# A change to a kernel

A Trainium2 kernel in Tile for eight cores. Each change is traced through the code before it is run; then its result is given, and at the end why.

## The inputs

From the reference program:

~~~python
kernel_name = 'mk_adj_resnorm_d4_adj_512_b93380'
~~~

The reference program's inputs, by name, type and shape, before any split over the cores:

~~~text
x: bfloat16 [2708, 512]
adj: bfloat16 [2708, 2708]
L0_gnn_W: bfloat16 [512, 512]
L0_gnn_b: bfloat16 [512]
L1_gnn_W_Q: bfloat16 [512, 512]
L1_gnn_W_K: bfloat16 [512, 512]
L1_gnn_W_V: bfloat16 [512, 512]
L2_gnn_Wq: bfloat16 [512, 512]
L2_gnn_bq: bfloat16 [512]
L2_gnn_Wk: bfloat16 [512, 512]
L2_gnn_bk: bfloat16 [512]
L2_gnn_Wv: bfloat16 [512, 512]
L2_gnn_bv: bfloat16 [512]
L3_gnn_W: bfloat16 [512, 512]
L3_gnn_b: bfloat16 [512]
~~~

## The kernel

This version passes the check below. Lines that stand in the diff are not repeated here, as marked.

~~~python
import math
from concourse import mybir
import concourse.bass as bass
from concourse.masks import make_identity
F32 = mybir.dt.float32
BF = mybir.dt.bfloat16
HF = mybir.dt.float16
ALU = mybir.AluOpType
ACTF = mybir.ActivationFunctionType
AX = mybir.AxisListType
N = 2708
D = 512
R = 8
L = 339
W = (128, 128, 83)
O = (0, 128, 256)
T = 3
W2 = W[2]
W2L = N - (R - 1) * L - O[2]
REM = N - 2 * R * 128
KU = (R, R, -(-REM // 128))
KT = sum(KU)
KBASE = (0, R, 2 * R)
KL = REM - (KU[2] - 1) * 128
CB = (0, R * 128, 2 * R * 128)
CW = (R * 128, R * 128, REM)
SL = D // R
ISQ = 1.0 / math.sqrt(D)
GROUPS = [list(range(8))]
MESH = ("core_a", "core_b", "hbm")
def input_shard_spec():
    return {
        "L0_gnn_W": (MESH, None),
        "L1_gnn_W_K": (MESH, None),
        "L2_gnn_Wk": (None, MESH),
        "L2_gnn_Wv": (MESH, None),
    }
def rows(k):
    return KL if k == KT - 1 else 128
def kernel(tc, ins, outs):
    nc = tc.nc
    adj, x, out = ins["adj"], ins["x"], outs[0]
    pid = nc.sync.partition_id()
    with (
        tc.sbuf_pool(name="cst", bufs=1) as cst,
        tc.sbuf_pool(name="big", bufs=1) as big,
        tc.sbuf_pool(name="wk", bufs=3) as wk,
        tc.tile_pool(name="dram", bufs=1, space=bass.MemoryType.DRAM) as dram,
        tc.psum_pool(name="tp", bufs=2) as tpp,
        tc.psum_pool(name="acc", bufs=2) as accp,
        tc.psum_pool(name="sps", bufs=4) as sp,
        tc.manual_schedule(),
    ):
        nc.scalar.preload_act_table_set("natural_log_exp_and_others")
        def load_w(key, name, tag):
            pool, bufs = (big, 3) if tag == "PT" else (cst, 1)
# ... lines 57 to 66 stand in the diff
            nc.sync.dma_start(out=A[:, t, :], in_=adj[bass.ds(row0 + O[t], 128), :])
        nc.sync.dma_start(out=A[0:W2L, 2, :], in_=adj[bass.ds(row0 + O[2], W2L), :])
        row4 = nc.s_assert_within(row0 + (O[2] + W2L) - 4 * (pid // 7), 0, N - (W2 - W2L),
# ... lines 70 to 77 stand in the diff
            r0, r1 = (0, 4) if h == 0 else (4, 7)
            nc.sync.dma_start(out=X[u][:, r0:r1, :], in_=xr[O[u]:O[u] + 128, r0:r1, :])
            if h == 1:
# ... lines 81 to 99 stand in the diff
            for i, key in enumerate(("L0_gnn_b", "L2_gnn_bv", "L3_gnn_b")):
                nc.sync.dma_start(out=bb[:, i, :], in_=ins[key].rearrange("(o d) -> o d", o=1).to_broadcast([128, D]))
        idb = cst.tile([128, 128], BF, name="idb")
        make_identity(nc, idb[:])
        idh = cst.tile([128, 128], HF, name="idh")
        nc.gpsimd.tensor_copy(idh[:], idb[:])
        idf = cst.tile([128, 128], F32, name="idf")
        nc.gpsimd.tensor_copy(idf[:], idb[:])
        ones = cst.tile([1, 128], BF, name="ones")
        nc.vector.memset(ones[:], 1.0)
        onesf = cst.tile([1, 128], F32, name="onesf")
        nc.vector.memset(onesf[:], 1.0)
# ... lines 112 to 118 stand in the diff
        nc.vector.memset(dg[:], 1.0)
        def spread(dst, src, pattern):
            with tc.collective(replica_groups=GROUPS, shared_outs=[dst], sems=1) as cc:
                inc = cc.remote_dma_broadcast_einops(dst, src, remote_sem=cc.sems[0], repeat=pattern)
                cc.wait_inc(cc.sems[0], inc, acquire=[dst])
# ... lines 124 to 130 stand in the diff
            n = SPLIT if t == 2 else N
            nc.vector.tensor_scalar(out=junk[0:w, 0:n], in0=A[0:w, t, 0:n], scalar1=1.0, scalar2=0.0, op0=ALU.mult,
                                    op1=ALU.add, accum_out=dg[0:w, t, 0:1])
            if n < N:
                nc.scalar.activation(junk[0:w, n:N], A[0:w, t, n:N], ACTF.Copy, accum_out=dg[0:w, t, 1:2])
                nc.vector.tensor_tensor(out=dg[0:w, t, 0:1], in0=dg[0:w, t, 0:1], in1=dg[0:w, t, 1:2], op=ALU.add)
        def pack_rest(t):
            w = W[t]
            nc.gpsimd.tensor_copy(Ar[0:w, t, 0:7 * W2].rearrange("p (r f) -> p r f", r=7),
                                  A[0:w, t, 0:7 * L].rearrange("p (r l) -> p r l", r=7)[:, :, O[2]:L])
            nc.gpsimd.tensor_copy(Ar[0:w, t, 7 * W2:REM], A[0:w, t, 7 * L + O[2]:N])
        def transpose_a(t, u, cp):
            w = W[t]
            ps = tpp.tile([128, R, 128], BF, name="tpA", tag="tp")
            for j in range(KU[u]):
                k = KBASE[u] + j
                m = rows(k)
                src = A[0:w, t, j * L + O[u]:j * L + O[u] + m] if u < 2 else Ar[0:w, t, j * 128:j * 128 + m]
                nc.tensor.transpose(ps[0:m, j, 0:w], src, idb[0:w, 0:w])
            full = KU[u] - (u == 2)
# ... lines 151 to 181 stand in the diff
        nc.sync.dma_start(out=disr[0:KL, KU[2] - 1:KU[2]],
# ... lines 183 to 197 stand in the diff
        for c in range(4):
            ps = accp.tile([128, D], BF, name="tpW", tag="acc")
# ... lines 200 to 217 stand in the diff
            for c in range(4):
                nc.vector.tensor_scalar(out=qb[:, c, :], in0=idb[:], scalar1=0.0, scalar2=qs[:, c:c + 1],
                                        op0=ALU.mult, op1=ALU.add)
        def g1_product():
            g["p"] = accp.tile([128, 4, SL], F32, name="gps", tag="acc")
            for m in range(4):
                for c in range(4):
                    nc.tensor.matmul(g["p"][:, m, :], lhsT=wqt[:, c, m * 128:(m + 1) * 128], rhs=wkt[:, c, :],
                                     start=(c == 0), stop=False)
                for c in range(4):
                    nc.tensor.matmul(g["p"][:, m, :], lhsT=qb[:, c, :], rhs=wkt[:, c, :], start=False, stop=(c == 3))
            nc.vector.tensor_reduce(out=gm[:, 0:1], in_=g["p"][:], op=ALU.max, axis=AX.XY, apply_absolute_value=True)
        def g1_max():
            g["m"] = accp.tile([128, 128], F32, name="mps", tag="acc")
            nc.tensor.matmul(g["m"][0:1, :], lhsT=gm[:, 0:1], rhs=idf[:], start=True, stop=True)
            nc.vector.tensor_reduce(out=gx[:], in_=g["m"][0:1, :], op=ALU.max, axis=AX.X)
            nc.vector.tensor_scalar(out=gx[:], in0=gx[:], scalar1=1e-30, scalar2=None, op0=ALU.max)
        def g1_scale():
# ... lines 236 to 243 stand in the diff
        def scale_x(k0, k1):
            for k in range(k0, k1):
                u = 0 if k < R else 1 if k < 2 * R else 2
                j, m = k - KBASE[u], rows(k)
                s = disg[0:m, j, u:u + 1] if u < 2 else disr[0:m, j:j + 1]
                nc.vector.tensor_scalar(out=X[u][0:m, j, :], in0=X[u][0:m, j, :], scalar1=s, scalar2=None,
                                        op0=ALU.mult)
        def xk(k, c):
            u = 0 if k < R else 1 if k < 2 * R else 2
            return X[u][0:rows(k), k - KBASE[u], c * 128:(c + 1) * 128]
        hps = [sp.tile([128, 256], F32, name="hps", tag="s") for c in range(4)]
        def hidden(k0, k1):
            for k in range(k0, k1):
                for c in range(4):
                    nc.tensor.matmul(hps[c][:], lhsT=xk(k, c), rhs=AT[0:rows(k), k, 0:256],
                                     start=(k == 0), stop=(k == KT - 1))
        scale_x(0, 4)
        hidden(0, 4)
        g1_mean()
        scale_x(4, 8)
        g1_product()
        scale_x(8, 10)
        hidden(4, 7)
        g1_max()
        scale_x(10, 12)
        hidden(7, 10)
        g1_scale()
        scale_x(12, KT)
        hidden(10, KT)
        res = []
        for t in range(T):
            r = wk.tile([128, D], F32, name="res")
            nc.vector.tensor_tensor(out=r[0:W[t], :], in0=xl[0:W[t], t, :], in1=bb[0:W[t], 0, :], op=ALU.add)
            res.append(r)
# ... lines 278 to 296 stand in the diff
            w = W[t]
            wp = w + w % 2
            ps = tpp.tile([128, 4, wp], HF, name="tpX", tag="tp")
            for c in range(4):
                nc.tensor.transpose(ps[:, c, 0:w], xs[layer][t][0:w, c * 128:(c + 1) * 128], idh[0:w, 0:w])
            ht = wk.tile([128, 4, w], HF, name="ht", tag=f"ht{t}", bufs=2)
            nc.scalar.copy(ht[:], ps[:, :, 0:w])
            hts[layer][t] = ht
        def project(ht, t, w):
            ps = accp.tile([128, D], F32, name="pj", tag="acc")
            for c in range(4):
                nc.tensor.matmul(ps[0:W[t], :], lhsT=ht[:, c, :], rhs=w(c), start=(c == 0), stop=(c == 3))
            return ps
        Hs, Vs, tts, vls = {}, {}, {}, {}
        def send_h(layer, u):
            H = big.tile([128, R, 4, W[u]], HF, name=f"H{layer}{u}", tag=f"H{u}")
            Hs[layer, u] = H
            spread(H[:], hts[layer][u][:], "R p c f -> S p R c f")
        def send_v(layer, u):
            if layer not in Vs:
                Vs[layer] = [big.tile([128, KU[i], D], BF, name=f"V{layer}{i}", tag=f"{'H' if layer == 3 else 'V'}{i}")
                             for i in range(T)]
            V, vl = Vs[layer], vls[layer, u]
            if u < 2:
                spread(V[u][:], vl[:], "R p f -> S p R f")
                return
            vd = dram.tile([R * W2, D], BF, name="vd")
            spread(vd[:], vl[0:W2, :], "R p f -> S (R p) f")
            n = (KU[2] - 1) * 128
            nc.sync.dma_start(out=V[2][:, 0:KU[2] - 1, :], in_=vd[0:n, :].rearrange("(k p) d -> p k d", p=128))
            nc.sync.dma_start(out=V[2][0:KL, KU[2] - 1, :], in_=vd[n:REM, :])
        G1 = cst.tile([128, 4, R, SL], HF, name="G1")
        G2 = cst.tile([128, 4, R, SL], BF, name="G2")
        crow = cst.tile([1, R, SL], BF, name="crow")
        packg = cst.tile([128, R, 9, SL], BF, name="packg")
        def left(layer, t):
            w, ht = W[t], hts[layer][t]
            ps = accp.tile([128, 4, w], F32, name="tt", tag="acc")
            for c in range(4):
                for k in range(4):
                    gk = (G1 if layer == 1 else G2)[:, k, 2 * c:2 * c + 2, :]
                    nc.tensor.matmul(ps[:, c, :], lhsT=gk, rhs=ht[:, k, :], start=(k == 0),
                                     stop=(k == 3 and layer == 1))
                if layer == 2:
                    nc.tensor.matmul(ps[:, c, :], lhsT=crow[:, 2 * c:2 * c + 2, :], rhs=ones[:, 0:w],
                                     start=False, stop=True)
            tt = wk.tile([128, 4, w], HF if layer == 1 else BF, name="tt", tag=f"tt{t}", bufs=1)
            nc.vector.tensor_scalar(out=tt[:], in0=ps[:], scalar1=1.0 if layer == 1 else ISQ / 2, scalar2=None,
                                    op0=ALU.mult)
            tts[layer, t] = tt
        def values(layer, t):
            w = W[t]
            ps = project(hts[layer][t], t, (lambda c: wv[:, c, :]) if layer == 1 else (lambda c: packg[:, :, c, :]))
            vl = wk.tile([128, D], BF, name="vl")
            if layer == 1:
                nc.scalar.copy(vl[0:w, :], ps[0:w, :])
            else:
                nc.vector.tensor_tensor(out=vl[0:w, :], in0=ps[0:w, :], in1=bb[0:w, 1, :], op=ALU.add)
            vls[layer, t] = vl
        def end0(t):
# ... lines 357 to 396 stand in the diff
            for c in range(4):
# ... lines 398 to 421 stand in the diff
                self.Pt = [wk.tile([128, N], BF, name="Pt") for t in range(T)]
                self.mx = [wk.tile([128, 6], F32, name="mx") for t in range(T)]
                self.nm = [wk.tile([128, T], F32, name="nm") for t in range(T)]
                self.sm = [wk.tile([128, T], F32, name="sm") for t in range(T)]
                self.fs = [wk.tile([128, T], F32, name="f") for t in range(T)]
                self.rss = [wk.tile([128, 5], F32, name="ss") for t in range(T)]
                self.PT = {}
            def scores(self, u, t):
                layer, w = self.layer, W[t]
                H, Pt, mx, nm, sm, fs = Hs[layer, u], self.Pt[t], self.mx[t], self.nm[t], self.sm[t], self.fs[t]
                S = big.tile([128, R * 128], F32, name="S", bufs=3)
                for g in range(2):
                    ps = sp.tile([128, 4, W[u]], F32, name="sps", tag="s")
                    for c in range(4):
                        nc.tensor.matmul(ps[0:w, :, :], lhsT=tts[layer, t][:, c, :], rhs=H[:, 4 * g:4 * g + 4, c, :],
                                         start=(c == 0), stop=(c == 3))
                    if u < 2:
                        src = ps[0:w, :, :]
                        if g == 0:
                            av = A[0:w, t, 0:4 * L].rearrange("p (r l) -> p r l", r=4)[:, :, O[u]:O[u] + 128]
                        else:
                            av = A[0:w, t, O[u] + 4 * L - 211:O[u] + 4 * L - 211 + 4 * L].rearrange(
                                "p (r l) -> p r l", r=4)[:, :, 211:L]
                        sv = S[0:w, g * 512:g * 512 + 512].rearrange("p (r f) -> p r f", r=4)
                    else:
                        c0 = g * 4 * W2
                        c1 = min(c0 + 4 * W2, REM)
                        src = ps[0:w, :, :].rearrange("p r f -> p (r f)")[:, 0:c1 - c0]
                        av = Ar[0:w, t, c0:c1]
                        sv = S[0:w, c0:c1]
                    nc.vector.tensor_tensor_reduce(
                        out=sv, in0=src, in1=av, scale=1.0 if layer == 1 else 2.0, scalar=-3.0e38,
# ... lines 454 to 462 stand in the diff
                                     scale=sc1[0:w, :] if layer == 1 else 1.0, accum_out=sm[0:w, u:u + 1])
            def rescale(self, t):
                w = W[t]
                for v in range(T - 1):
                    p = self.Pt[t][0:w, CB[v]:CB[v] + CW[v]]
                    nc.vector.tensor_scalar(out=p, in0=p, scalar1=self.fs[t][0:w, v:v + 1], scalar2=None, op0=ALU.mult)
            def total(self, t):
                w, ss = W[t], self.rss[t]
                nc.vector.tensor_tensor_reduce(out=ss[0:w, 0:T], in0=self.sm[t][0:w, :], in1=self.fs[t][0:w, :],
                                               scale=1.0, scalar=0.0, op0=ALU.mult, op1=ALU.add,
                                               accum_out=ss[0:w, 3:4])
                nc.vector.reciprocal(ss[0:w, 4:5], ss[0:w, 3:4])
            def transpose_p(self, t, u):
                w = W[t]
                if u == 0:
                    self.PT[t] = big.tile([128, KT, w], BF, name="PT", bufs=3)
                PT = self.PT[t]
                ps = tpp.tile([128, R, w + w % 2], BF, name="tpP", tag="tp")
                for j in range(KU[u]):
                    k = KBASE[u] + j
                    m = rows(k)
                    nc.tensor.transpose(ps[0:m, j, 0:w], self.Pt[t][0:w, k * 128:k * 128 + m], idb[0:w, 0:w])
                full = KU[u] - (u == 2)
                cp = act if u == 1 else dve
                cp(PT[:, KBASE[u]:KBASE[u] + full, :], ps[:, 0:full, 0:w])
                if u == 2:
                    act(PT[0:KL, KT - 1, :], ps[0:KL, full, 0:w])
            def apply(self, t, hooks):
                layer, w, V = self.layer, W[t], Vs[self.layer]
                pv = accp.tile([128, D], F32, name="pv", tag="acc")
                for k in range(KT):
                    u = 0 if k < R else 1 if k < 2 * R else 2
                    nc.tensor.matmul(pv[0:w, :], lhsT=self.PT[t][0:rows(k), k, :],
# ... lines 496 to 517 stand in the diff
                self.apply(1, {3: [lambda: tp(2, 1)], 7: [lambda: tp(2, 2), lambda: self.total(2)],
                               14: [lambda: transpose_x(nl, 0)], 17: [lambda: after(0)]})
                self.apply(2, {13: [lambda: transpose_x(nl, 1)], 16: [lambda: after(1)]})
        left(1, 0)
        values(1, 0)
        left(1, 1)
        values(1, 1)
        transpose_x(1, 2)
        send_h(1, 2)
        crp = accp.tile([128, SL], F32, name="crp", tag="acc")
        for c in range(4):
            nc.tensor.matmul(crp[0:1, :], lhsT=bqt[:, c:c + 1], rhs=wk2s[:, c, :], start=(c == 0), stop=(c == 3))
        act(pack[0:1, 8, :], crp[0:1, :])
        at = Attention(1)
        at.scores(0, 0)
        left(1, 2)
        values(1, 2)
        for u in range(T):
            send_v(1, u)
# ... lines 537 to 551 stand in the diff
        values(2, 0)
        left(2, 1)
        transpose_x(2, 2)
        send_h(2, 2)
        values(2, 1)
        at = Attention(2)
        at.scores(0, 0)
        at.scores(0, 1)
        left(2, 2)
        values(2, 2)
        for u in range(T):
            send_v(2, u)
        at.scores(1, 0)
        at.scores(1, 1)
        at.scores(0, 2)
        at.scores(2, 0)
# ... lines 568 to 591 stand in the diff
                                 rhs=V[u][0:rows(k), j, :], start=(k == 0), stop=(k == KT - 1))
        pool3(0, 0)
        transpose_x(3, 2)
# ... lines 595 to 615 stand in the diff
            base = (R - 1) * L + O[t]
            nc.sync.dma_start(out=out[base:base + w, :], in_=Og[t][0:w, R - 1, :])
~~~

## The check

Each version is built for the chip and then run in the instruction-level simulator with its race detector on. The run must end, and the outputs must be finite and agree with the reference within bounds. A version can fail by a data race, a semaphore race, a deadlock, NaN or inf, wrong values, a read of memory that it has not written, or a refusal by the build. The simulator fills memory that was never written with NaN and refuses most reads of bytes that still belong to an earlier tile. Tile gives a tile its slot at its first write; tiles of one tag take their slots in the order in which the code first writes them, while other ready work may be reordered; a deadlock over slots is found when the kernel is built.

## Change 1, to the kernel above

~~~diff
--- before.py
+++ after.py
@@ -57,10 +57,12 @@
             w = pool.tile([128, 4, D], BF, name=name, tag=tag, bufs=bufs)
             nc.sync.dma_start(out=w[:], in_=ins[key].rearrange("(c p) d -> p c d", p=128))
             return w
-        def load_s(key, name):
+        def load_s(eng, key, name):
             w = cst.tile([SL, D], BF, name=name)
-            nc.sync.dma_start(out=w[:], in_=ins[key][:, :])
+            eng.dma_start(out=w[:], in_=ins[key][:, :])
             return w
+        w0s = load_s(nc.scalar, "L0_gnn_W", "w0s")
+        wks = load_s(nc.scalar, "L1_gnn_W_K", "wks")
         A = big.tile([128, T, N], BF, name="A")
         row0 = pid * L
         for t in range(2):
@@ -70,8 +72,6 @@
                                   skip_runtime_bounds_check_because="core 7 is moved back by 4 rows")
         nc.sync.dma_start(out=A[W2L:W2, 2, :], in_=adj[bass.ds(row4, W2 - W2L), :])
         wq = load_w("L1_gnn_W_Q", "wq", "r0")
-        wks = load_s("L1_gnn_W_K", "wks")
-        w0s = load_s("L0_gnn_W", "w0s")
         X = [big.tile([128, KU[u], D], BF, name=f"X{u}", tag=f"V{u}") for u in range(T)]
         xr = x[0:R * L - L, :].rearrange("(r l) d -> l r d", l=L)
         def load_x(u, h):
@@ -81,19 +81,22 @@
                 b = 7 * L + O[u]
                 nc.sync.dma_start(out=X[u][:, 7, :], in_=x[b:b + 128, :])
         load_x(0, 0)
-        load_x(0, 1)
-        load_x(1, 0)
-        load_x(1, 1)
-        for r in range(R):
-            src, n, dst = r * L + O[2], (W2L if r == R - 1 else W2), r * W2
-            while n:
-                k, p = divmod(dst, 128)
-                m = min(n, 128 - p)
-                nc.sync.dma_start(out=X[2][p:p + m, k, :], in_=x[src:src + m, :])
-                src, dst, n = src + m, dst + m, n - m
         xl = big.tile([128, T, D], BF, name="xl")
         bb = cst.tile([128, 3, D], BF, name="bb")
+        def load_more(dis):
+            gate = dram.tile([1, T], F32, name="gate")
+            nc.sync.dma_start(out=gate[:], in_=dis[0:1, :])
+            load_x(0, 1)
+            load_x(1, 0)
+            load_x(1, 1)
         def load_rest():
+            for r in range(R):
+                src, n, dst = r * L + O[2], (W2L if r == R - 1 else W2), r * W2
+                while n:
+                    k, p = divmod(dst, 128)
+                    m = min(n, 128 - p)
+                    nc.sync.dma_start(out=X[2][p:p + m, k, :], in_=x[src:src + m, :])
+                    src, dst, n = src + m, dst + m, n - m
             nc.sync.dma_start(out=xl[:, 0:2, :], in_=x[bass.ds(row0, 256), :].rearrange("(t p) d -> p t d", p=128))
             nc.sync.dma_start(out=xl[0:W2L, 2, :], in_=x[bass.ds(row0 + O[2], W2L), :])
             nc.sync.dma_start(out=xl[W2L:W2, 2, :], in_=x[bass.ds(row4, W2 - W2L), :])
@@ -112,7 +115,8 @@
         eps = cst.tile([128, 2], F32, name="eps")
         nc.vector.memset(eps[:, 0:1], 1e-5)
         nc.vector.memset(eps[:, 1:2], 1e-8)
-        pack1 = cst.tile([128, 8 * SL + 2], BF, name="pack1")
+        w0t = cst.tile([128, 4, SL], BF, name="w0t")
+        pack1 = cst.tile([128, 2 * SL + 1], F32, name="pack1")
         pack = cst.tile([128, 9, SL], BF, name="pack")
         nc.vector.memset(pack[:, 8, :], 0.0)
         dg = cst.tile([128, T, 2], F32, name="dg")
@@ -124,7 +128,7 @@
         dve, act = nc.vector.tensor_copy, nc.scalar.copy
         Ar = big.tile([128, T, REM], BF, name="Ar")
         AT = big.tile([128, KT, L], BF, name="AT")
-        SPLIT = 1700
+        SPLIT = 1900
         def degree(t):
             w = W[t]
             junk = wk.tile([128, N], BF, name="junk", tag="Pt")
@@ -151,31 +155,41 @@
             cp(AT[:, KBASE[u]:KBASE[u] + full, O[t]:O[t] + w], ps[:, 0:full, 0:w])
             if u == 2:
                 cp(AT[0:KL, KT - 1, O[t]:O[t] + w], ps[0:KL, full, 0:w])
-        degree(0)
-        pack_rest(0)
-        transpose_a(0, 0, dve)
-        transpose_a(0, 1, act)
-        transpose_a(0, 2, act)
-        degree(1)
-        pack_rest(1)
-        transpose_a(1, 0, act)
-        transpose_a(1, 1, dve)
-        degree(2)
-        pack_rest(2)
+        def transpose_s(src, dst):
+            ps = accp.tile([128, 4, SL], BF, name="tpS", tag="acc")
+            for c in range(4):
+                nc.tensor.transpose(ps[:, c, :], src[:, c * 128:(c + 1) * 128], idb[0:SL, 0:SL])
+            nc.scalar.copy(dst, ps[:])
         dis = cst.tile([128, T], F32, name="dis")
         lnd = cst.tile([128, T], F32, name="lnd")
-        nc.scalar.activation(lnd[:], dg[:, :, 0], ACTF.Ln, bias=eps[:, 1:2])
-        nc.scalar.activation(dis[:], lnd[:], ACTF.Exp, scale=-0.5)
         disg = cst.tile([128, R, 2], F32, name="disg")
         disd = dram.tile([R, W2], F32, name="disd")
         disr = cst.tile([128, KU[2]], F32, name="disr")
-        with tc.collective(replica_groups=GROUPS, shared_outs=[disg[:], disd[:]], sems=2) as cc:
+        w0g = cst.tile([128, R, 4, SL], BF, name="w0g")
+        wkt = cst.tile([128, 4, SL], BF, name="wkt")
+        with tc.collective(replica_groups=GROUPS, shared_outs=[disg[:], disd[:], w0g[:]], sems=3) as cc:
+            transpose_s(w0s, w0t[:])
+            transpose_s(wks, wkt[:])
+            inc3 = cc.remote_dma_broadcast_einops(w0g[:], w0t[:], remote_sem=cc.sems[2], repeat="R p c f -> S p R c f")
+            degree(0)
+            pack_rest(0)
+            transpose_a(0, 0, dve)
+            transpose_a(0, 1, act)
+            transpose_a(0, 2, act)
+            degree(1)
+            pack_rest(1)
+            degree(2)
+            nc.scalar.activation(lnd[:], dg[:, :, 0], ACTF.Ln, bias=eps[:, 1:2])
+            nc.scalar.activation(dis[:], lnd[:], ACTF.Exp, scale=-0.5)
+            pack_rest(2)
             inc = cc.remote_dma_broadcast_einops(disg[:], dis[:, 0:2], remote_sem=cc.sems[0],
                                                  repeat="R p f -> S p R f")
             inc2 = cc.remote_dma_broadcast_einops(disd[:], dis[0:W2, 2:3], remote_sem=cc.sems[1],
                                                   repeat="R p f -> S R (p f)")
+            load_more(dis)
             cc.wait_inc(cc.sems[0], inc, acquire=[disg[:]])
             cc.wait_inc(cc.sems[1], inc2, acquire=[disd[:]])
+            cc.wait_inc(cc.sems[2], inc3, acquire=[w0g[:]])
         dflat = disd[:, :].rearrange("r p -> (r p)")
         nc.sync.dma_start(out=disr[:, 0:KU[2] - 1],
                           in_=dflat[0:(KU[2] - 1) * 128].rearrange("(k p) -> p k", p=128))
@@ -183,15 +197,17 @@
                           in_=dflat[(KU[2] - 1) * 128:REM].rearrange("(p k) -> p k", k=1))
         load_rest()
         wv = load_w("L1_gnn_W_V", "wv", "r2")
-        wvs = load_s("L2_gnn_Wv", "wvs")
+        wvs = load_s(nc.sync, "L2_gnn_Wv", "wvs")
         w2q = load_w("L2_gnn_Wq", "w2q", "PT")
         wk2s = cst.tile([128, 4, SL], BF, name="wk2s")
         nc.sync.dma_start(out=wk2s[:], in_=ins["L2_gnn_Wk"].rearrange("(c p) s -> p c s", p=128))
         bq4 = cst.tile([4, 128], BF, name="bq4")
         nc.sync.dma_start(out=bq4[:], in_=ins["L2_gnn_bq"].rearrange("(c p) -> c p", p=128))
+        transpose_a(1, 0, act)
+        transpose_a(1, 1, dve)
         transpose_a(1, 2, act)
         transpose_a(2, 0, dve)
-        transpose_a(2, 1, dve)
+        transpose_a(2, 1, act)
         transpose_a(2, 2, dve)
         wqt = big.tile([128, 4, D], BF, name="wqt", tag="PT", bufs=3)
         qs = cst.tile([128, 4], F32, name="qs")
@@ -200,18 +216,10 @@
             for r in range(4):
                 nc.tensor.transpose(ps[:, r * 128:(r + 1) * 128], wq[:, r, c * 128:(c + 1) * 128], idb[:])
             nc.scalar.activation(wqt[:, c, :], ps[:], ACTF.Copy, accum_out=qs[:, c:c + 1])
-        def transpose_s(src, dst):
-            ps = accp.tile([128, 4, SL], BF, name="tpS", tag="acc")
-            for c in range(4):
-                nc.tensor.transpose(ps[:, c, :], src[:, c * 128:(c + 1) * 128], idb[0:SL, 0:SL])
-            nc.scalar.copy(dst, ps[:])
-        wkt = cst.tile([128, 4, SL], BF, name="wkt")
-        transpose_s(wks, wkt[:])
-        transpose_s(w0s, pack1[:, 0:4 * SL].rearrange("p (c f) -> p c f", c=4))
-        qb = cst.tile([128, 4, 128], BF, name="qb")
+        qb = wk.tile([128, 4, 128], BF, name="qb", tag="vl")
         gm = cst.tile([128, 2], F32, name="gm")
         gx = cst.tile([1, 1], F32, name="gx")
-        pack1g = cst.tile([128, R, 8 * SL + 2], BF, name="pack1g")
+        pack1g = cst.tile([128, R, 2 * SL + 1], F32, name="pack1g")
         g = {}
         def g1_mean():
             nc.vector.tensor_scalar(out=qs[:], in0=qs[:], scalar1=-1.0 / D, scalar2=None, op0=ALU.mult)
@@ -236,8 +244,8 @@
             mps = g["m"]
             nc.tensor.matmul(mps[:, 0:1], lhsT=onesf[:], rhs=gx[:], start=True, stop=True)
             nc.vector.reciprocal(gm[:, 1:2], mps[:, 0:1])
-            nc.vector.tensor_copy(pack1[:, 8 * SL:8 * SL + 2].bitcast(F32), mps[:, 0:1])
-            nc.vector.tensor_scalar(out=pack1[:, 4 * SL:8 * SL].bitcast(HF),
+            nc.vector.tensor_copy(pack1[:, 2 * SL:2 * SL + 1], mps[:, 0:1])
+            nc.vector.tensor_scalar(out=pack1[:, 0:2 * SL].bitcast(HF),
                                     in0=g["p"][:].rearrange("p c f -> p (c f)"),
                                     scalar1=gm[:, 1:2], scalar2=None, op0=ALU.mult)
             spread(pack1g[:], pack1[:], "R p f -> S p R f")
@@ -278,19 +286,22 @@
         h0 = big.tile([128, 4, L], BF, name="h0")
         for c in range(4):
             (dve, act)[c % 2](h0[:, c, 0:256], hps[c][:])
-        def layernorm(xp, t, odt, name):
+        def layernorm(xp, t, odt, name, ebias=None):
             w = W[t]
             st = wk.tile([128, 6], F32, name="st")
             mv = wk.tile([128, 2], F32, name="mv")
             rs = wk.tile([128, 2], F32, name="rs")
             nc.vector.bn_stats(out=st[0:w, :], in_=xp[0:w, :])
             nc.vector.bn_aggr(out=mv[0:w, :], in_=st[0:w, :])
-            nc.scalar.activation(rs[0:w, 0:1], mv[0:w, 1:2], ACTF.Ln, bias=eps[0:w, 0:1])
+            nc.scalar.activation(rs[0:w, 0:1], mv[0:w, 1:2], ACTF.Ln,
+                                 bias=eps[0:w, 0:1] if ebias is None else ebias)
             nc.scalar.activation(rs[0:w, 1:2], rs[0:w, 0:1], ACTF.Exp, scale=-0.5)
-            xn = wk.tile([128, D], odt, name=name, tag="x", bufs=6)
-            nc.vector.tensor_scalar(out=xn[0:w, :], in0=xp[0:w, :], scalar1=mv[0:w, 0:1], scalar2=rs[0:w, 1:2],
-                                    op0=ALU.subtract, op1=ALU.mult)
-            return xn
+            def end():
+                xn = wk.tile([128, D], odt, name=name, tag="x", bufs=6)
+                nc.vector.tensor_scalar(out=xn[0:w, :], in0=xp[0:w, :], scalar1=mv[0:w, 0:1], scalar2=rs[0:w, 1:2],
+                                        op0=ALU.subtract, op1=ALU.mult)
+                return xn
+            return end
         xs = {1: {}, 2: {}, 3: {}}
         hts = {1: {}, 2: {}, 3: {}}
         def transpose_x(layer, t):
@@ -357,40 +368,48 @@
             w = W[t]
             ps = accp.tile([128, D], F32, name="y0", tag="acc")
             for c in range(4):
-                nc.tensor.matmul(ps[0:w, :], lhsT=h0[:, c, O[t]:O[t] + w], rhs=pack1g[:, :, c * SL:(c + 1) * SL],
+                nc.tensor.matmul(ps[0:w, :], lhsT=h0[:, c, O[t]:O[t] + w], rhs=w0g[:, :, c, :],
                                  start=(c == 0), stop=(c == 3))
-            xp = wk.tile([128, D], F32, name="xp")
+            xp = wk.tile([128, D], F32, name="xp", bufs=2)
             nc.vector.scalar_tensor_tensor(out=xp[0:w, :], in0=ps[0:w, :], scalar=dis[0:w, t:t + 1],
                                            in1=res[t][0:w, :], op0=ALU.mult, op1=ALU.add)
-            xs[1][t] = layernorm(xp, t, HF, "x1")
+            return xp
         hp2 = sp.tile([128, 4, W2], F32, name="hp2", tag="s")
         def hidden2(c):
             for k in range(KT):
                 nc.tensor.matmul(hp2[:, c, :], lhsT=xk(k, c), rhs=AT[0:rows(k), k, O[2]:L],
                                  start=(k == 0), stop=(k == KT - 1))
         hidden2(0)
-        end0(0)
-        end0(1)
+        xp0 = end0(0)
+        norm0 = layernorm(xp0, 0, HF, "x1")
+        xp1 = end0(1)
+        xs[1][0] = norm0()
         hidden2(1)
         hidden2(2)
         transpose_x(1, 0)
         send_h(1, 0)
+        xs[1][1] = layernorm(xp1, 1, HF, "x1")()
         hidden2(3)
-        dve(h0[:, :, O[2]:L], hp2[:])
+        act(h0[:, :, O[2]:L], hp2[:])
         transpose_x(1, 1)
         send_h(1, 1)
         smax = cst.tile([128, 2], F32, name="smax")
         ratio = cst.tile([128, R], F32, name="ratio")
-        srs = pack1g[:, :, 8 * SL:8 * SL + 2].bitcast(F32)
+        srs = pack1g[:, :, 2 * SL:2 * SL + 1]
         nc.vector.tensor_reduce(out=smax[:, 0:1], in_=srs, op=ALU.max, axis=AX.XY)
         sc1 = cst.tile([128, 1], F32, name="sc1")
+        nsc1 = cst.tile([128, 1], F32, name="nsc1")
         nc.vector.tensor_scalar(out=sc1[:], in0=smax[:, 0:1], scalar1=ISQ, scalar2=None, op0=ALU.mult)
+        nc.vector.tensor_scalar(out=nsc1[:], in0=smax[:, 0:1], scalar1=-ISQ, scalar2=None, op0=ALU.mult)
         nc.vector.reciprocal(smax[:, 1:2], smax[:, 0:1])
         nc.vector.tensor_scalar(out=ratio[:].unsqueeze(2), in0=srs, scalar1=smax[:, 1:2], scalar2=None, op0=ALU.mult)
         for r in range(R):
-            nc.vector.tensor_scalar(out=G1[:, :, r, :],
-                                    in0=pack1g[:, r, 4 * SL:8 * SL].bitcast(HF).rearrange("p (c f) -> p c f", c=4),
-                                    scalar1=ratio[:, r:r + 1], scalar2=None, op0=ALU.mult)
+            part = pack1g[:, r, 0:2 * SL].bitcast(HF).rearrange("p (c f) -> p c f", c=4)
+            if r % 2:
+                nc.scalar.activation(G1[:, :, r, :], part, ACTF.Copy, scale=ratio[:, r:r + 1])
+            else:
+                nc.vector.tensor_scalar(out=G1[:, :, r, :], in0=part, scalar1=ratio[:, r:r + 1], scalar2=None,
+                                        op0=ALU.mult)
         transpose_s(wvs, pack[:, 0:4, :])
         g2 = accp.tile([128, 4, SL], F32, name="g2", tag="acc")
         for m in range(4):
@@ -398,24 +417,34 @@
                 nc.tensor.matmul(g2[:, m, :], lhsT=w2q[:, c, m * 128:(m + 1) * 128], rhs=wk2s[:, c, :],
                                  start=(c == 0), stop=(c == 3))
         act(pack[:, 4:8, :], g2[:])
-        end0(2)
+        norm2 = layernorm(end0(2), 2, HF, "x1")
         bqp = tpp.tile([128, 4], BF, name="bqp", tag="tp")
         nc.tensor.transpose(bqp[:], bq4[:], idb[0:4, 0:4])
         bqt = cst.tile([128, 4], BF, name="bqt")
         act(bqt[:], bqp[:])
+        xs[1][2] = norm2()
         cnt = cst.tile([128, T], F32, name="cnt")
-        rdeg = cst.tile([128, T], F32, name="rdeg")
-        rdeg1 = cst.tile([128, T], F32, name="rdeg1")
-        def count():
-            nc.vector.memset(cnt[:], 1.0)
+        deg1 = cst.tile([128, T], F32, name="deg1")
+        dege = cst.tile([128, T], F32, name="dege")
+        cnt2 = cst.tile([128, T, 2], F32, name="cnt2")
+        nc.vector.memset(cnt2[:], 1.0)
+        db = big.tile([128, T, D], BF, name="db", tag="xl")
+        crs = {}
+        def count(t):
+            w = W[t]
+            for h in range(2):
+                junk = big.tile([128, N // 2], BF, name="S", bufs=3)
+                nc.vector.tensor_scalar(out=junk[0:w, :], in0=A[0:w, t, h * N // 2:(h + 1) * N // 2], scalar1=0.0,
+                                        scalar2=0.0, op0=ALU.not_equal, op1=ALU.add, accum_out=cnt2[0:w, t, h:h + 1])
+        def count_end():
+            nc.vector.tensor_tensor(out=cnt[:], in0=cnt2[:, :, 0], in1=cnt2[:, :, 1], op=ALU.add)
+            nc.vector.tensor_scalar(out=cnt[:], in0=cnt[:], scalar1=1.0, scalar2=None, op0=ALU.max)
+            nc.vector.tensor_scalar(out=deg1[:], in0=cnt[:], scalar1=1.0, scalar2=None, op0=ALU.add)
+            nc.vector.tensor_tensor(out=dege[:], in0=cnt[:], in1=cnt[:], op=ALU.mult)
+            nc.vector.tensor_scalar(out=dege[:], in0=dege[:], scalar1=1e-5, scalar2=None, op0=ALU.mult)
             for t in range(T):
-                w = W[t]
-                junk = wk.tile([128, N], BF, name="junk", tag="Pt")
-                nc.vector.tensor_scalar(out=junk[0:w, :], in0=A[0:w, t, :], scalar1=0.0, scalar2=0.0,
-                                        op0=ALU.not_equal, op1=ALU.add, accum_out=cnt[0:w, t:t + 1])
-            nc.vector.tensor_scalar(out=cnt[:], in0=cnt[:], scalar1=1.0, scalar2=None, op0=ALU.max)
-            nc.vector.reciprocal(rdeg[:], cnt[:])
-            nc.vector.tensor_scalar(out=rdeg1[:], in0=rdeg[:], scalar1=1.0, scalar2=None, op0=ALU.add)
+                nc.vector.tensor_scalar(out=db[:, t, :], in0=bb[:, 2, :], scalar1=cnt[:, t:t + 1], scalar2=None,
+                                        op0=ALU.mult)
         class Attention:
             def __init__(self, layer):
                 self.layer = layer
@@ -454,9 +483,10 @@
                         op0=ALU.mult if layer == 1 else ALU.add, op1=ALU.max,
                         accum_out=mx[0:w, 2 * u + g:2 * u + g + 1])
                 nu = nm[0:w, u:u + 1]
-                nc.vector.tensor_reduce(out=nu, in_=mx[0:w, 0:2 * u + 2], op=ALU.max, axis=AX.X, negate=True)
-                if layer == 1:
-                    nc.vector.tensor_scalar(out=nu, in0=nu, scalar1=sc1[0:w, :], scalar2=None, op0=ALU.mult)
+                neg = wk.tile([128, 6], F32, name="neg")
+                nc.vector.tensor_scalar(out=neg[0:w, 0:2 * u + 2], in0=mx[0:w, 0:2 * u + 2],
+                                        scalar1=nsc1[0:w, :] if layer == 1 else -1.0, scalar2=3.0e38, op0=ALU.mult,
+                                        op1=ALU.min, accum_out=nu)
                 if u == T - 1:
                     nc.scalar.activation(fs[0:w, :], nm[0:w, :], ACTF.Exp, bias=nu, scale=-1.0)
                 nc.scalar.activation(Pt[0:w, CB[u]:CB[u] + CW[u]], S[0:w, 0:CW[u]], ACTF.Exp, bias=nu,
@@ -496,22 +526,23 @@
                                      rhs=V[u][0:rows(k), k - KBASE[u], :], start=(k == 0), stop=(k == KT - 1))
                     for hook in hooks.get(k, ()):
                         hook()
-                xp = wk.tile([128, D], F32, name="xp")
+                xp = wk.tile([128, D], F32, name="xp", bufs=2)
                 nc.vector.scalar_tensor_tensor(out=xp[0:w, :], in0=pv[0:w, :], scalar=self.rss[t][0:w, 4:5],
                                                in1=xs[layer][t][0:w, :], op0=ALU.mult, op1=ALU.add)
-                xs[layer + 1][t] = layernorm(xp, t, HF, f"x{layer + 1}")
+                xs[layer + 1][t] = layernorm(xp, t, HF, f"x{layer + 1}")()
             def end_scores(self, first):
                 for u, t in first:
                     self.scores(u, t)
             def finish(self, after):
                 tp = self.transpose_p
                 tp(0, 0)
+                self.scores(2, 2)
                 tp(0, 1)
-                self.scores(2, 2)
+                self.rescale(1)
                 tp(0, 2)
                 self.total(0)
+                tp(1, 0)
                 self.rescale(2)
-                tp(1, 0)
                 self.apply(0, {5: [lambda: tp(1, 1)], 11: [lambda: tp(1, 2)], 17: [lambda: tp(2, 0)]})
                 self.total(1)
                 nl = self.layer + 1
@@ -537,15 +568,18 @@
         spread(packg[:], pack[:], "R p c f -> S p R c f")
         nc.gpsimd.tensor_copy(G2[:], packg[:, :, 4:8, :].rearrange("p r c f -> p c r f"))
         nc.gpsimd.tensor_copy(crow[:], packg[0:1, :, 8, :])
+        count(0)
         at.scores(0, 1)
+        count(1)
         at.scores(0, 2)
+        count(2)
         at.scores(1, 0)
+        count_end()
         at.scores(2, 0)
         at.scores(1, 1)
         at.rescale(0)
         at.scores(2, 1)
         at.scores(1, 2)
-        at.rescale(1)
         w3 = load_w("L3_gnn_W", "w3", "r0")
         at.finish(lambda t: send_h(2, t))
         left(2, 0)
@@ -568,24 +602,27 @@
         at.scores(1, 2)
         at.rescale(0)
         at.scores(2, 1)
-        count()
-        at.rescale(1)
-        cres = {}
+        dxs = {}
         def begin3(t):
             w = W[t]
             ps = project(hts[3][t], t, lambda c: w3[:, c, :])
             vl = wk.tile([128, D], BF, name="vl")
             act(vl[0:w, :], ps[0:w, :])
             vls[3, t] = vl
-            cr = wk.tile([128, D], F32, name="cr", tag="res")
-            nc.vector.scalar_tensor_tensor(out=cr[0:w, :], in0=ps[0:w, :], scalar=rdeg1[0:w, t:t + 1],
-                                           in1=bb[0:w, 2, :], op0=ALU.mult, op1=ALU.add)
-            cres[t] = cr
+            cr = wk.tile([128, D], BF, name="cr")
+            nc.vector.scalar_tensor_tensor(out=cr[0:w, :], in0=ps[0:w, :], scalar=deg1[0:w, t:t + 1],
+                                           in1=db[0:w, t, :], op0=ALU.mult, op1=ALU.add)
+            crs[t] = cr
+            dx = wk.tile([128, D], F32, name="dx", tag="res")
+            nc.scalar.activation(dx[0:w, :], xs[3][t][0:w, :], ACTF.Copy, scale=cnt[0:w, t:t + 1])
+            dxs[t] = dx
             send_v(3, t)
         at.finish(begin3)
         avs = [sp.tile([128, D], F32, name="av", tag="s") for t in range(T)]
         def pool3(u, t):
             w, V = W[t], Vs[3]
+            if u == 1:
+                nc.tensor.matmul(avs[t][0:w, :], lhsT=idb[0:w, 0:w], rhs=crs[t][0:w, :], start=False, stop=False)
             for j in range(KU[u]):
                 k = KBASE[u] + j
                 nc.tensor.matmul(avs[t][0:w, :], lhsT=AT[0:rows(k), k, O[t]:O[t] + w],
@@ -595,21 +632,20 @@
         pool3(0, 1)
         begin3(2)
         pool3(0, 2)
-        for t in range(T):
-            pool3(1, t)
-        for t in range(T):
-            pool3(2, t)
+        pool3(1, 0)
+        pool3(1, 1)
+        pool3(2, 0)
+        pool3(2, 1)
+        pool3(1, 2)
+        pool3(2, 2)
         Og = [big.tile([W[u], R, D], BF, name=f"O{u}", tag=f"V{u}") for u in range(T)]
         orr = out[0:(R - 1) * L, :].rearrange("(r l) d -> l r d", l=L)
         for t in range(T):
             w = W[t]
-            y = wk.tile([128, D], F32, name="y", tag="xp")
-            nc.vector.scalar_tensor_tensor(out=y[0:w, :], in0=avs[t][0:w, :], scalar=rdeg[0:w, t:t + 1],
-                                           in1=cres[t][0:w, :], op0=ALU.mult, op1=ALU.add)
-            xp = wk.tile([128, D], F32, name="xp")
-            nc.vector.scalar_tensor_tensor(out=xp[0:w, :], in0=y[0:w, :], scalar=0.0, in1=xs[3][t][0:w, :],
+            xp = wk.tile([128, D], F32, name="xp", bufs=2)
+            nc.vector.scalar_tensor_tensor(out=xp[0:w, :], in0=avs[t][0:w, :], scalar=0.0, in1=dxs[t][0:w, :],
                                            op0=ALU.max, op1=ALU.add)
-            o = layernorm(xp, t, BF, "xo")
+            o = layernorm(xp, t, BF, "xo", dege[0:w, t:t + 1])()
             spread(Og[t][:], o[0:w, :], "R p f -> S p R f")
             nc.sync.dma_start(out=orr[O[t]:O[t] + W[t], :, :], in_=Og[t][:, 0:R - 1, :])
             w = W2L if t == 2 else W[t]
~~~

### Trace

**Step 1. The hunks in order.**
- `load_s` gains `eng`; `w0s` and `wks` load on `nc.scalar`, ahead of A.
- X: only `load_x(0, 0)` stays early. `load_more(dis)` holds a DRAM tile `gate` and three loads; X[2] goes to `load_rest`.
- New `w0t`; `pack1` becomes F32 [128, 129]. `SPLIT` becomes 1900.
- The first collective gets `w0g`, a third semaphore, and the degree, pack and transpose work inside it. Part of `transpose_a` moves behind it.
- `qb` moves to `wk` tag `vl`; `pack1g` becomes F32 [128, 8, 129].
- `layernorm` returns `end`, with optional `ebias`.
- `end0` reads `w0g`; `xp` has 2 slots; half of G1 is on ScalarE.
- `count` is split, its scratch is named `S`; `db` takes tag `xl`.
- The score maximum uses `tensor_scalar` with `accum_out`; `rescale` calls move.
- The last layer is multiplied through by the neighbour count, and `crs` enters PSUM by a matmul.

**Step 2. Early loads and transposes.** Does `transpose_s(w0s, w0t[:])` have all its inputs? `w0s` is [64, 512], written by its DMA. `idb` is made before the collective, and `accp` and `act` exist. Four transposes of [64, 128] write `ps[:, c, :]`, each [128, 64], and together fill [128, 4, 64]. The BF output matches the BF input, and runs of 64 two-byte elements start on 4-byte boundaries, which the Trainium skill's PSUM page asks of such transposes. Two `tpS` tiles take two `acc` slots; each is freed by its ScalarE copy. `wkt` is therefore written before `g1_product`. No gap here.

**Step 3. The gate.** Can the sync queue stall for ever on `in_=dis[0:1, :]`? `dis` needs `dg`, which needs A; all A loads stand earlier on sync. `dis` is wholly written because `dg` was set to 1.0 over [128, 3, 2]. The collective's waits come after `load_more` in the text, and nothing needed by a peer's three sends depends on the later X loads. No cycle is formed. `gate` is written once and read by nobody, so it carries no further hazard.

**Step 4. Three broadcasts.** Could one wait be met by another's increment? `inc3` goes to `cc.sems[2]`, `inc` to `sems[0]`, `inc2` to `sems[1]`; each has its own `wait_inc` and acquires its own buffer. `w0g` is in `shared_outs`. The DMA page of the Trainium skill warns against two transfers sharing a semaphore; here they do not. Compute inside the `with` reads and writes only local tiles, never `disg`, `disd` or `w0g`. How the builder treats long bodies there is not printed.

**Step 5. X and AT readiness.** X[2] is now written in `load_rest`; is it read sooner? The first read is `scale_x(12, KT)` at k=16, far below. REM = 2708 − 2048 = 660, so KU[2] = 6 and KL = 20; the loop text is unchanged. X[0] rows 4..7 and X[1] come from `load_more`, before `scale_x(4, 8)`. AT columns for t=1 come from `transpose_a(1, 0..2)`, for t=2 from the three calls after; `hidden` reads 0:256 later. `pack_rest(2)` precedes `transpose_a(2, 2)`. All reads follow writes in code.

**Step 6. pack1 layout.** Do offsets agree? `pack1[:, 0:128].bitcast(HF)` gives 256 halves = 4·64, matching `g["p"]` flattened. Column 128 receives `mps`. All 129 words are written, so the spread ships no NaN. `srs = pack1g[:, :, 128:129]` is [128, 8, 1]; `part` is 256 halves split c=4, f=64, and `G1[:, :, r, :]` is [128, 4, 64]. Odd r uses a Copy with a [128, 1] scale, an operand ScalarE takes. `w0g[:, :, c, :]` is [128, 8, 64] = 512 columns, in the old R-then-f order. Consistent.

**Step 7. Slots.** `qb` is vl number 0; `values(1, 0)`, `(1, 1)` take the next two slots and `values(1, 2)` reuses `qb`'s, whose last reader is `g1_product`. Both are 1024 bytes. `xp`: xp0 and xp1 live together; `end0(2)` takes xp0's slot after `norm0()` and its stats have read it. `x` holds 6: x1×3, x2×3, x3 over x1, xo over x2. `dx` takes the `res` slots, whose readers were the three `end0`. `db` takes `xl`, last read in building `res`; every db element is written from `bb[:, 2, :]`. Two halves of `count` take `S` slots (2708 of 4096 bytes), freed with no later reader. No circular wait appears.

**Step 8. Space.** Growth: cr +3072, w0g +4096, w0t +512, neg and small tiles about +200. Savings: xp −2048, qb −1024, pack1g −4096, pack1 −512. The net is about 200 bytes; the total is not formed here.

**Step 9. The new maximum.** Is `accum_out` the maximum, negated? `degree` uses op1=add with seed 0.0 to sum, so op1 is the reduction. Here it is min with 3.0e38 over mx·(−s), which equals −s·max for s > 0. `nsc1` is −max·ISQ, and the maxima are at least 1e-30. For each t, u runs 0, 1, 2 in both layers, so `mx[0:2u+2]` is written. `neg` and `nu` are F32.

**Step 10. Moved rescales.** `fs[1]` is set in `scores(2, 1)`, before `finish`. `rescale(1)` then stands before `tp(1, 0)`; `rescale(2)` follows `scores(2, 2)` and stands before `tp(2, 0)`, the hook at k=17. The removed `at.rescale(1)` occurs in both layers' bodies, so none is doubled.

**Step 11. Last layer's algebra.** Old: relu(av/n + ps(1/n + 1) + b) + x, eps 1e-5. Times n: relu(av + ps(n+1) + nb) + nx, eps 1e-5·n². `deg1` = n+1, `db` = nb, `dx` = nx, `dege` = n²·1e-5. The layernorm is scale-free, so values agree. `cnt` is the sum of two 1354-column halves, in F32. Rounding `cr` to BF costs about 2^-9 relative, similar to the BF output `xo`.

**Step 12. crs in PSUM.** Does `start=False, stop=False` meet set bits? In `pool3(0, t)` k=0 started the group over the same rows and all 512 columns; each `avs[t]` fills its own bank. For t=2, `begin3(2)` precedes `pool3(1, 2)`. `crs[0]` and `crs[1]` come from the hooks in `finish`. `stop` remains at k=21, in `pool3(2, t)`. The added operand is added exactly once.

**Step 13. Weighing.** No fault was found. The riskiest new access is the read of `w0g` in `end0`, closed by `cc.wait_inc(cc.sems[2], inc3, acquire=[w0g[:]])`; next is `db` over `xl`. Remaining doubt lies in the collective's long body, the space total and the BF rounding of `cr`. A pass is expected.

Verdict before the run: it passes the check (chance of passing: 82 in 100).

### Result

The version passed the check.

## Why change 1 passed

A near version produced NaN or inf:

~~~text
concourse.bass_interp.WorkerFailure: Worker process crashed during simulation: 7 (exit code 1)
Worker 7 raised bass_rust.NonfiniteError: pack1_153 has 128 nan elements, 0.3875968992248062%
~~~

From that version to this one:

~~~diff
--- before.py
+++ after.py
@@ -117,5 +117,5 @@
         nc.vector.memset(eps[:, 1:2], 1e-8)
         w0t = cst.tile([128, 4, SL], BF, name="w0t")
-        pack1 = cst.tile([128, 4 * SL + 2], HF, name="pack1")
+        pack1 = cst.tile([128, 2 * SL + 1], F32, name="pack1")
         pack = cst.tile([128, 9, SL], BF, name="pack")
         nc.vector.memset(pack[:, 8, :], 0.0)
@@ -220,5 +220,5 @@
         gm = cst.tile([128, 2], F32, name="gm")
         gx = cst.tile([1, 1], F32, name="gx")
-        pack1g = cst.tile([128, R, 4 * SL + 2], HF, name="pack1g")
+        pack1g = cst.tile([128, R, 2 * SL + 1], F32, name="pack1g")
         g = {}
         def g1_mean():
@@ -245,6 +245,6 @@
             nc.tensor.matmul(mps[:, 0:1], lhsT=onesf[:], rhs=gx[:], start=True, stop=True)
             nc.vector.reciprocal(gm[:, 1:2], mps[:, 0:1])
-            nc.vector.tensor_copy(pack1[:, 4 * SL:4 * SL + 2].bitcast(F32), mps[:, 0:1])
-            nc.vector.tensor_scalar(out=pack1[:, 0:4 * SL],
+            nc.vector.tensor_copy(pack1[:, 2 * SL:2 * SL + 1], mps[:, 0:1])
+            nc.vector.tensor_scalar(out=pack1[:, 0:2 * SL].bitcast(HF),
                                     in0=g["p"][:].rearrange("p c f -> p (c f)"),
                                     scalar1=gm[:, 1:2], scalar2=None, op0=ALU.mult)
@@ -396,5 +396,5 @@
         smax = cst.tile([128, 2], F32, name="smax")
         ratio = cst.tile([128, R], F32, name="ratio")
-        srs = pack1g[:, :, 4 * SL:4 * SL + 2].bitcast(F32)
+        srs = pack1g[:, :, 2 * SL:2 * SL + 1]
         nc.vector.tensor_reduce(out=smax[:, 0:1], in_=srs, op=ALU.max, axis=AX.XY)
         sc1 = cst.tile([128, 1], F32, name="sc1")
@@ -405,5 +405,5 @@
         nc.vector.tensor_scalar(out=ratio[:].unsqueeze(2), in0=srs, scalar1=smax[:, 1:2], scalar2=None, op0=ALU.mult)
         for r in range(R):
-            part = pack1g[:, r, 0:4 * SL].rearrange("p (c f) -> p c f", c=4)
+            part = pack1g[:, r, 0:2 * SL].bitcast(HF).rearrange("p (c f) -> p c f", c=4)
             if r % 2:
                 nc.scalar.activation(G1[:, :, r, :], part, ACTF.Copy, scale=ratio[:, r:r + 1])
~~~

The most fragile place is the mixed payload in `pack1`: fp16 products and one fp32 scale in one tile. The near version declares it `HF`, [128, 258], and writes the scale through `.bitcast(F32)` into its last two elements. All 258 are written. Yet the message reports 128 NaN elements in `pack1_153`, 0.3876 %, which is 128 of 128·258: one element in each row. Every row holds the same scale, which the `onesf` matmul broadcasts. Its low 16 bits, read as fp16, likely had the exponent field all ones and a nonzero fraction, which is NaN and not inf; the message gives a count, not the column. The upper half looks like NaN or inf only for a scale of 2^121 or more.

`pack1 = cst.tile([128, 2 * SL + 1], F32, name="pack1")` reverses the view: the scale is a true fp32 word, and the fp16 pairs sit under `.bitcast(HF)`. A pair reads as a non-finite fp32 only if its upper half is 0x7F80 or above in magnitude, already an fp16 NaN. The products are divided by their own maximum, so they stay near 1 or below.

The message does not state the deciding rule, but its share of one element in 258, and a repair that changes only the declared view of the same bytes, fit it: finiteness is judged in the dtype of the view through which an operand is read, and the spread reads `pack1[:]` without a bitcast, so in the declared dtype. The earlier kernel used `BF`, where the low half needs eight ones in the exponent instead of five; only the data protected it there.

The trace in hindsight. The forecast was right, but its reason for `pack1` was incomplete. Step 6 checks the offsets correctly (256 halves, the scale in word 128), then says "All 129 words are written, so the spread ships no NaN". That inference is false: the near version also wrote all 258 elements and had 128 NaN. The dtype of the view that is read decides, here the declared one in `pack1[:]`, and the trace never asked how each half reads in it. Recounts hold elsewhere: KU[2] = 6, KL = 20, last k = 21. Step 8's net growth of about 200 bytes is rounded high: the large items cancel at 7680 bytes, which leaves `neg`, `nsc1` and `cnt2`, 100 bytes per partition before padding. Step 4 left the builder's treatment of the long collective body open and step 8 the space total; step 13 doubted the rounding of `cr`. The pass settles these three for the simulator; no chip run is shown.

To carry over. When a tile carries two dtypes through `bitcast`, check how each part's bits read in the dtype of every view through which they are read (the declared dtype where a read takes no bitcast), as well as that every byte is written. Here an fp32 word under an fp16 tile could read as NaN, while finite fp16 pairs under an fp32 tile could not.
